# A change to a kernel

A Trainium2 kernel in raw Bass. Each change is traced through the code before it is run; then its result is given, and at the end why.

## The inputs

From the reference program:

~~~python
kernel_name = 'mk_xattn_ffn_d2_seqx_r4_b618c0'
~~~

The reference program's inputs, by name, type and shape:

~~~text
x: float32 [4, 1024, 256]
ctx_768: float32 [4, 77, 192]
mask_BxS2_bk0: bool [4, 77]
L0_xattn_ln_x_g: float32 [192]
L0_xattn_ln_x_b: float32 [192]
L0_xattn_ln_l_g: float32 [256]
L0_xattn_ln_l_b: float32 [256]
L0_xattn_qn_g: float32 [64]
L0_xattn_kn_g: float32 [64]
L0_xattn_Wq: float32 [256, 256]
L0_xattn_Wkv: float32 [512, 192]
L0_xattn_Wlkv: float32 [512, 256]
L0_xattn_Wo: float32 [256, 256]
L0_xattn_bo: float32 [256]
L0_ffn_clip_x: float32 [1]
L0_ffn_clip_down: float32 [1]
L0_ffn_w_gate: float32 [704, 256]
L0_ffn_w_up: float32 [704, 256]
L0_ffn_w_down: float32 [256, 704]
L1_xattn_Wq: float32 [256, 256]
L1_xattn_bq: float32 [256]
L1_xattn_Wk: float32 [192, 256]
L1_xattn_bk: float32 [256]
L1_xattn_Wv: float32 [192, 256]
L1_xattn_bv: float32 [256]
L1_xattn_Wo: float32 [256, 256]
L1_xattn_bo: float32 [256]
L1_ffn_Wg: float32 [256, 8]
L1_ffn_bg: float32 [8]
L1_ffn_Wt: float32 [256, 1]
L1_ffn_bt: float32 [1]
L1_ffn_W1: float32 [8, 256, 1024]
L1_ffn_b1: float32 [8, 1024]
L1_ffn_W2: float32 [8, 1024, 256]
L1_ffn_b2: float32 [8, 256]
~~~

## The kernel

This version passes the check below. Parts that the changes do not touch are left out, as marked.

~~~python
from contextlib import ExitStack
import concourse.bass as bass
from concourse import mybir
F32 = mybir.dt.float32
F32R = mybir.dt.float32r
BF16 = mybir.dt.bfloat16
ALU = mybir.AluOpType
ACT = mybir.ActivationFunctionType
AX = mybir.AxisListType
RMAX = bass.bass_isa.ReduceOp.max
ds = bass.ds
P = 128
B, S, D = 4, 1024, 256
T = B * S // P
TB = S // P
KD = D // P
C, DC = 77, 192
DC1 = DC - P
H0, E0 = 4, 64
KOFF = 80
NKEY = KOFF + S
NK = 1 + TB
# ... lines 23 to 29 left out
CH = 512
TC = CH // P
NCH = B * S // CH
# ... lines 33 to 38 left out
class Link:
    def __init__(self, eng, sem, base=0):
        self.eng, self.sem, self.base, self.n = eng, sem, base, 0
    def __call__(self, ins):
        ins.then_inc(self.sem, 1)
        self.n += 1
        self.eng.wait_ge(self.sem, self.base + self.n)
    def turn(self, base):
        self.base, self.n = base, 0
class Core:
    def __init__(self, nc, ctx):
        self.nc, self.ctx = nc, ctx
        self.psum = ctx.enter_context(nc.psum_tensor("psum", [P, 8, 512], F32))
# ... lines 52 to 57 stand in the diff
    act.wait_ge(k.s_taken, n + 1)
    act.activation(k.taken[:], k.ones[0:1, 0:1], ACT.Copy).then_inc(k.s_taken, 1)
def f32(ap):
    return ap.bitcast(F32)
def row_on_all(vec, n=P):
    return vec.partition_broadcast(n)
def norm_stats(dve, link, k, rows, ntiles, width, tile_of, mean, var, raw, tmp):
    for t in range(ntiles):
        dve.bn_stats(raw[0:rows, t, :], tile_of(t)).then_inc(link.sem, 1)
        link.n += 1
    dve.wait_ge(link.sem, link.base + link.n)
    col = lambda i: raw[0:rows, 0:ntiles, i]
    link(dve.tensor_tensor(tmp[0:rows, 0:ntiles], col(1), col(4), ALU.add))
    link(dve.tensor_scalar(mean, tmp[0:rows, 0:ntiles], 0.5, None, ALU.mult))
    link(dve.tensor_tensor(tmp[0:rows, 0:ntiles], col(1), col(4), ALU.subtract))
    link(dve.scalar_tensor_tensor(tmp[0:rows, 0:ntiles], tmp[0:rows, 0:ntiles], 0.25,
                                  tmp[0:rows, 0:ntiles], ALU.mult, ALU.mult))
    link(dve.tensor_tensor(var, col(2), col(5), ALU.add))
    link(dve.scalar_tensor_tensor(var, var, 1.0 / width, tmp[0:rows, 0:ntiles], ALU.mult, ALU.add))
# ... lines 77 to 79 left out
def setup(k, a, ctxc, ctx0):
# ... lines 81 to 83 left out
    k.ones = k.sb("ones", [P, P])
# ... lines 85 to 94 left out
    k.s_store = k.sem("s_store")
    k.s_taken = k.sem("s_taken")
# ... lines 97 to 103 left out
    k.gam = k.sb("gam", [P, 2 * H0, E0], F32, ctx0)
# ... lines 105 to 107 left out
    ctx = ExitStack()
    Wq = k.sb("rWq", [P, 2, D], F32, ctx)
# ... lines 110 to 129 left out
    s_w = k.sem("s_w")
    s_small = k.sem("s_small")
    s_x = k.sem("s_x")
    s_ident = k.sem("s_ident")
    s_turned = k.sem("s_turned")
    s_hi = k.sem("s_hi")
    s_lo = k.sem("s_lo")
    s_dve = k.sem("s_dve0")
    s_pool = k.sem("s_pool0")
    s_var = k.sem("s_var0")
    NB = 4
    with nc.Block() as block:
# ... lines 142 to 152 left out
        def _(pool):
            link = Link(pool, s_pool)
            link(pool.memset(k.ident[:], 0.0))
            pool.affine_select(out=k.ident[:], in_=k.ident[:], compare_op=ALU.not_equal, fill=1.0,
                               base=0, pattern=[[-1, P]], channel_multiplier=1).then_inc(s_ident, 1)
# ... lines 158 to 170 left out
        def _(act):
# ... lines 172 to 174 left out
            for i, name in enumerate(("L0_xattn_ln_x_g", "L0_xattn_ln_x_b")):
# ... lines 176 to 185 left out
            for j, (src, dst, i, at) in enumerate(jobs):
                act.wait_ge(s_turned, j + 1)
                m, n = src.shape[1], src.shape[0]
                act.activation(dst["hi"][0:m, i, at:at + n], k.bank[j % NB][0:m, 0:n], ACT.Copy).then_inc(s_hi, 1)
        @block.tensor
        def _(pe):
            pe.wait_ge(s_w, 5 * 16)
            pe.wait_ge(s_ident, 1)
            for j, (src, dst, i, at) in enumerate(jobs):
                if j >= NB:
                    pe.wait_ge(s_lo, j - NB + 1)
                m, n = src.shape[1], src.shape[0]
                pe.transpose(k.bank[j % NB][0:m, 0:n], src, k.ident[0:n, 0:n]).then_inc(s_turned, 1)
        @block.vector
        def _(dve):
            link = Link(dve, s_dve)
# ... lines 202 to 204 left out
            dve.sem_inc(s_var, 1)
            dve.wait_ge(s_small, 11 * 16)
            link(dve.tensor_copy(k.gam[:, 0:H0, :], gr[:, 0:1, :].broadcast_to([P, H0, E0])))
            link(dve.tensor_copy(k.gam[:, H0:2 * H0, :], gr[:, 1:2, :].broadcast_to([P, H0, E0])))
            link(dve.tensor_scalar(k.gam[:, 0:H0, :], k.gam[:, 0:H0, :], float(E0) ** -0.5, None, ALU.mult))
            for dst, src in ((k.mask[:], mb[:]), (k.maskT[0:C, :], mbT[0:C, :])):
                link(dve.tensor_scalar(dst, src, -1.0, -MASKED, ALU.add, ALU.mult))
            for j, (src, dst, i, at) in enumerate(jobs):
                dve.wait_ge(s_hi, j + 1)
                m, n = src.shape[1], src.shape[0]
                dve.tensor_tensor(dst["lo"][0:m, i, at:at + n], k.bank[j % NB][0:m, 0:n],
                                  f32(dst["hi"][0:m, i, at:at + n]), ALU.subtract).then_inc(s_lo, 1)
            dve.wait_ge(s_x, B * 16)
            norm_stats(dve, link, k, P, T, D, lambda t: k.X[:, t, :], k.mean[:], k.var[:], k.bnraw, k.bntmp)
            dve.sem_inc(s_var, 1)
    ctx.close()
def latent_attention(k, ctx0):
    nc = k.nc
    ctx = ctx0
    sb = lambda name, shape, dt=F32: k.sb(name, shape, dt, ctx)
    N1 = NK
# ... lines 226 to 233 stand in the diff
    SQ = G[:].rearrange("p u h e -> p u (h e)")
    QAs = sb("QAs", [P, 2, H0, 2, E0], F32R)
    KAs = sb("KAs", [P, 2, H0, 2, E0], F32R)
    QBs = sb("QBs", [P, TB, H0, E0 + 2], F32R)
    QA = sb("QA", [P, H0, S], F32R)
    QB = sb("QB", [P, H0, S], F32R)
    KA = sb("KA", [P, H0, NKEY], F32R)
# ... lines 241 to 257 stand in the diff
        return 4 if h == 0 and t % 2 else 0
    with nc.Block() as block:
        @block.gpsimd
        def _(pool):
            link = Link(pool, s["init"])
# ... lines 263 to 269 stand in the diff
                    pool.tensor_tensor(rn[0:r, j, h0:], ss[0:r, j, h0:], k.mhalf[0:r, h0:2 * H0], ALU.pow)\
                        .then_inc(s["rn"], 1)
                for j in range(N1):
                    pool.wait_ge(s["G"], b * N1 + j + 1)
# ... lines 274 to 287 stand in the diff
            dve.wait_ge(s["init"], 3)
            dve.sem_inc(s["xadd"], 1)
            with dve.Fori(0, B) as b:
                link.turn(b * n_dve_turn)
                def z(j):
                    if j >= 2:
                        dve.wait_ge(s["turned"], b * N1 + j - 1)
                    if j < TB:
                        dve.tensor_scalar(Z[:, j % 2, :], k.X[:, ds(b * TB + j, 1), :].rearrange("p a d -> p (a d)"),
                                          k.mean[:, ds(b * TB + j, 1)], k.rstd[:, ds(b * TB + j, 1)],
                                          ALU.subtract, ALU.mult).then_inc(s["z"], 1)
                    else:
                        dve.tensor_scalar(Z[0:C, j % 2, 0:DC], k.CT[0:C, ds(b, 1), :].rearrange("p a d -> p (a d)"),
                                          k.cmean[0:C, ds(b, 1)], k.crstd[0:C, ds(b, 1)],
                                          ALU.subtract, ALU.mult).then_inc(s["z"], 1)
                def mean_squares(j):
                    r, h0 = (P, 0) if j < TB else (C, H0)
                    dve.wait_ge(s["sq"], b * N1 + j + 1)
                    link(dve.tensor_reduce(ss[0:r, j, h0:], SQ[0:r, j % 2, h0 * E0:].rearrange("p (h e) -> p h e", e=E0),
                                           AX.X, ALU.add))
                    dve.tensor_scalar(ss[0:r, j, h0:], ss[0:r, j, h0:], 1.0 / E0, 1e-16, ALU.mult, ALU.max)\
                        .then_inc(s["rnr"], 1)
                z(0)
                dve.tensor_copy(mcur[0:C, :], k.maskT[0:C, ds(b, 1)])
                z(1)
                for j in range(N1):
# ... lines 314 to 317 left out
                    parts = [(slice(0, P), slice(0, KD))] if j < TB else [(slice(0, P), 0), (slice(0, DC1), 1)]
                    for rows, kk in parts:
                        link(dve.tensor_copy(lnS["hi"][rows, j % 2, kk, 0:w], lnF[rows, j % 2, kk, 0:w]))
                        link(dve.tensor_tensor(lnS["lo"][rows, j % 2, kk, 0:w], lnF[rows, j % 2, kk, 0:w],
                                               f32(lnS["hi"][rows, j % 2, kk, 0:w]), ALU.subtract))
                    dve.sem_inc(s["split"], 1)
                    if j + 2 < N1:
                        z(j + 2)
                    if j >= 1:
                        mean_squares(j - 1)
                mean_squares(N1 - 1)
                dve.wait_ge(s["kept"], (b + 1) * N1)
                for j in range(N1 + 1):
                    if j < N1:
# ... lines 332 to 338 stand in the diff
                        i = j - 1
                        u = i % 2
                        dve.wait_ge(s["GF"], b * N1 + i + 1)
                        if i >= 2:
                            dve.wait_ge(s["kturned"], b * N1 + i - 1)
                            dve.wait_ge(s["qturned"], b * TB + i - 1)
                        r = slice(0, P) if i < TB else slice(0, C)
                        link(dve.tensor_copy(KAs[r, u, :, 0, :], G[r, u, H0:]))
                        if i < TB:
                            link(dve.tensor_copy(QAs[:, u], G[:, u, 0:H0].unsqueeze(2).broadcast_to([P, H0, 2, E0])))
                            dve.tensor_tensor(QBs[:, i, :, 0:E0], G[:, u, 0:H0], f32(QAs[:, u, :, 0, :]),
# ... lines 350 to 355 stand in the diff
                            n = b * H0 * TB + h * TB + t
                            u = t % 2
                            cb = coarse_banks(h, t)
                            dve.wait_ge(s["mm"], n + 1)
                            dve.tensor_tensor(mx[:, u, 0:C], bank[cb + 2][:, 0:C],
                                              k.mask[:, ds(b, 1), :].rearrange("p a c -> p (a c)"), ALU.add)
# ... lines 362 to 376 stand in the diff
                        dve.wait_ge(s["otf"], n + 1)
                        if t >= 2:
                            dve.wait_ge(s["yo"], n - 1)
                        link(dve.tensor_copy(OS["hi"][:, t % 2], OT[:, t % 2]))
                        dve.tensor_tensor(OS["lo"][:, t % 2], OT[:, t % 2], f32(OS["hi"][:, t % 2]),
                                          ALU.subtract).then_inc(s["osplit"], 1)
                    if t >= 1:
                        n = b * TB + t - 1
                        dve.wait_ge(s["yo"], n + 1)
                        dve.wait_ge(s["bo"], n + 1)
                        xt = k.X[:, ds(n, 1), :].rearrange("p a d -> p (a d)")
                        dve.tensor_tensor(xt, bank[2 + (t - 1) % 2][:, 0:D], xt, ALU.add).then_inc(s["xadd"], 1)
                assert link.n == n_dve_turn, link.n
        @block.scalar
        def _(act):
            act.wait_ge(s["init"], 3)
            with act.Fori(0, B) as b:
                def norm_out(j):
                    act.wait_ge(s["turned"], b * N1 + j + 1)
                    if j >= 2:
                        act.wait_ge(s["split"], b * N1 + j - 1)
                    w, gb = (P, k.lng) if j < TB else (C, k.lnc)
                    for kk in range(KD):
                        r = P if (j < TB or kk == 0) else DC1
                        i = act.activation(lnF[0:r, j % 2, kk, 0:w], bank[j % 2][0:r, kk * P:kk * P + w], ACT.Identity,
                                           bias=gb[0:r, 1, kk:kk + 1], scale=gb[0:r, 0, kk:kk + 1])
                    i.then_inc(s["lnF"], 1)
                norm_out(0)
                for j in range(N1):
                    if j + 1 < N1:
                        norm_out(j + 1)
                    act.wait_ge(s["proj"], b * N1 + j + 1)
                    if j >= 2:
                        act.wait_ge(s["rnr"], b * N1 + j - 1)
                    else:
                        act.wait_ge(s["xadd"], b * TB + 1)
# ... lines 413 to 419 stand in the diff
                for j in range(N1):
                    r = P if j < TB else C
                    o = off(0 if j == TB else j + 1)
                    act.wait_ge(s["kturned"], b * N1 + j + 1)
                    kb = bank[j % 2][:, :].rearrange("p (h t) -> p h t", t=P)
                    act.activation(KA[:, :, o:o + r], kb[:, :, 0:r], ACT.Copy)
                    act.activation(KB[0:E0, :, o:o + r], kb[0:E0, :, 0:r], ACT.Copy).then_inc(s["kst"], 1)
                    if j < TB:
                        act.wait_ge(s["qturned"], b * TB + j + 1)
                        act.activation(QA[:, :, j * P:(j + 1) * P],
                                       bank[2 + j % 2][:, :].rearrange("p (h t) -> p h t", t=P),
                                       ACT.Copy).then_inc(s["qst"], 1)
                def max_rows(h, half):
                    n = b * H0 * 2 + h * 2 + half
                    act.wait_ge(s["bturned"], n + 1)
                    act.activation(QB[0:E0 + 1, h, half * 512:(half + 1) * 512], bank[3][0:E0 + 1, :], ACT.Copy)\
# ... lines 436 to 458 stand in the diff
                    if t >= 2:
                        act.wait_ge(s["osplit"], n - 1)
                    act.activation(OT[:, t % 2].rearrange("p k t -> p (k t)"), bank[t % 2][:, 0:D], ACT.Copy)\
                        .then_inc(s["otf"], 1)
        @block.tensor
        def _(pe):
            pe.wait_ge(s["init"], 3)
            with pe.Fori(0, B) as b:
                pe.wait_ge(s["xadd"], b * TB + 1)
                def turn(j):
                    pe.wait_ge(s["z"], b * N1 + j + 1)
                    if j >= 2:
                        pe.wait_ge(s["lnF"], b * N1 + j - 1)
                    r, w = (P, D) if j < TB else (C, DC)
                    for kk in range(KD):
                        m = min(w, (kk + 1) * P) - kk * P
                        i = pe.transpose(bank[j % 2][0:m, kk * P:kk * P + r], Z[0:r, j % 2, kk * P:kk * P + m],
                                         k.ident[0:r, 0:r])
                    i.then_inc(s["turned"], 1)
                turn(0)
                for j in range(N1):
                    if j + 1 < N1:
                        turn(j + 1)
                    pe.wait_ge(s["split"], b * N1 + j + 1)
                    if j >= 2:
                        pe.wait_ge(s["kept"], b * N1 + j - 1)
# ... lines 485 to 500 left out
                pe.wait_ge(s["kept"], (b + 1) * N1)
                for j in range(N1):
# ... lines 503 to 506 left out
                    for h in range(H0):
                        i = pe.transpose(bank[j % 2][:, h * P:h * P + r],
                                         f32(KAs[0:r, j % 2, h]).rearrange("p a e -> p (a e)"), k.ident[0:r, 0:r])
                    i.then_inc(s["kturned"], 1)
                    if j < TB:
                        if j >= 2:
                            pe.wait_ge(s["qst"], b * TB + j - 1)
                        for h in range(H0):
                            i = pe.transpose(bank[2 + j % 2][:, h * P:(h + 1) * P],
                                             f32(QAs[:, j % 2, h]).rearrange("p a e -> p (a e)"), k.ident[:])
# ... lines 517 to 519 left out
                def coarse(h, t):
                    n = b * H0 * TB + h * TB + t
                    cb = coarse_banks(h, t)
                    if h:
                        pe.wait_ge(s["mneg"], n)
                    elif t >= 2:
                        pe.wait_ge(s["mneg"], n - 1)
                    for c, (k0, k1) in enumerate(((KOFF, KOFF + 512), (KOFF + 512, NKEY), (0, C + 1))):
                        i = pe.matmul(bank[cb + c][:, 0:k1 - k0], QA[:, h, t * P:(t + 1) * P], KA[:, h, k0:k1],
                                      start=True, stop=True)
                    i.then_inc(s["mm"], 1)
                def shift_rows(h, half):
                    n = b * H0 * TB + h * TB + half * TC
                    pe.wait_ge(s["mneg"], n + TC)
                    if h or half:
                        pe.wait_ge(s["bst"], b * H0 * 2 + h * 2 + half)
                    for t in range(TC):
# ... lines 537 to 551 stand in the diff
                    if h or q:
                        pe.wait_ge(s["on"], n)
                    for t in range(TC):
                        i = pe.transpose(bank[7][:, t * 66:t * 66 + E0 + 1], OU[0:E0 + 1, q, t * P:(t + 1) * P],
                                         k.ident[0:E0 + 1, 0:E0 + 1])
                    i.then_inc(s["oturned"], 1)
                for t in range(TB):
# ... lines 559 to 590 stand in the diff
                        n = b * TB + t
                        if t >= 2:
                            pe.wait_ge(s["otf"], n - 1)
                        for kk in range(KD):
                            i = pe.transpose(bank[t % 2][:, kk * P:(kk + 1) * P], O[:, t, kk * P:(kk + 1) * P], k.ident[:])
                        i.then_inc(s["o2turned"], 1)
                    if t >= 1:
                        n, u = b * TB + t - 1, (t - 1) % 2
                        pe.wait_ge(s["osplit"], n + 1)
                        if t >= 3:
                            pe.wait_ge(s["xadd"], n)
                        m = 0
                        for x, y in (("hi", "hi"), ("hi", "lo"), ("lo", "hi")):
                            for kk in range(KD):
                                i = pe.matmul(bank[2 + u][:, 0:D], OS[x][:, u, kk, :], k.WO[y][:, kk, :],
# ... lines 606 to 613 stand in the diff
    norm_stats(dve, link, k, P, TB, D, lambda t: k.X[:, b * TB + t, :], k.mean[:, sl], k.var[:, sl],
               k.bnraw[:, sl], k.bntmp[:, sl])
    dve.sem_inc(s_stat, 1)
def x_rstd(k, pool, link, s_stat, s_rstd, b):
    pool.wait_ge(s_stat, b + 1)
    sl = slice(b * TB, (b + 1) * TB)
    inverse_root(pool, link, k.rstd[:, sl], k.var[:, sl], k.mhalf[:, 0:TB])
    pool.sem_inc(s_rstd, 1)
def z_chunk(k, dve, Zbuf, n, sem):
    for t in range(TC):
        i = dve.tensor_scalar(Zbuf[:, t, :], k.X[:, ds(n * TC + t, 1), :].rearrange("p a d -> p (a d)"),
                              k.mean[:, ds(n * TC + t, 1)], k.rstd[:, ds(n * TC + t, 1)],
                              ALU.subtract, ALU.mult)
    i.then_inc(sem, 1)
def turn_chunk(k, pe, Zbuf, b0, sem):
# ... lines 629 to 631 left out
    i.then_inc(sem, 1)
def round_clip(dve, link, t, inverse):
    link(dve.tensor_scalar(t, t, inverse, MAGIC, ALU.mult, ALU.add))
    return dve.tensor_scalar(t, t, MAGIC + QMAX, MAGIC - QMAX - 1.0, ALU.min, ALU.max)
def quantised_ffn(k, a, ctx):
    nc = k.nc
    sb = lambda name, shape, dt=F32: k.sb(name, shape, dt, ctx)
    bank = k.bank
    yT = sb("yT", [P, KD, B * S])
    xq = sb("xq", [P, KD, B * S], BF16)
    H = sb("H", [P, J0, B * S])
    Hq = xq[:].rearrange("p k t -> p (k t)")[:, 0:2 * J0 * CH].rearrange("p (u j t) -> p u j t", u=2, j=J0)
    Zc = sb("Zc", [P, 2, TC, D])
    SG = yT[:, 0, 0:3 * CH].rearrange("p (u t) -> p u t", u=3)
# ... lines 646 to 654 left out
    sc = sb("sc", [P, 16])
# ... lines 656 to 661 left out
    s = {n: k.sem(f"f_{n}") for n in ("padded w clip stat rstd wint diag sbc wturned wkept z zt yt ymaxed ymaxall sig scaled "
                                      "rounded whole gate silu up hmaxed hmaxall hscaled hround hwhole down y added "
                                      "dve pool").split()}
# ... lines 665 to 673 left out
    with nc.Block() as block:
        @block.sync
        def _(sp):
# ... lines 677 to 681 left out
            sp.dma_start(sc[:, 0:1], row_on_all(a["L0_ffn_clip_x"])).then_inc(s["clip"], 16)
            sp.dma_start(sc[:, 1:2], row_on_all(a["L0_ffn_clip_down"])).then_inc(s["clip"], 16)
        @block.gpsimd
        def _(pool):
            link = Link(pool, s["pool"])
            pool.sem_inc(s["added"], 2)
# ... lines 688 to 693 left out
            pool.partition_all_reduce(sc[:, 5:6], sc[:, 4:5], P, RMAX).then_inc(s["ymaxall"], 1)
            pool.wait_ge(s["hmaxed"], NCH + 1)
            pool.partition_all_reduce(sc[:, 9:10], sc[:, 8:9], P, RMAX).then_inc(s["hmaxall"], 1)
# ... lines 697 to 704 left out
        def _(dve):
            link = Link(dve, s["dve"])
            dve.sem_inc(s["up"], 3)
            dve.sem_inc(s["y"], 2)
# ... lines 709 to 742 left out
            dve.tensor_reduce(sc[:, 4:5], ymax[:], AX.X, ALU.max).then_inc(s["ymaxed"], 1)
# ... lines 744 to 751 left out
            dve.sem_inc(s["scaled"], 1)
            for n in range(NCH):
                round_clip(dve, link, yT[:, :, n * CH:(n + 1) * CH], sc[:, 7:8]).then_inc(s["rounded"], 1)
# ... lines 755 to 766 left out
            dve.tensor_reduce(sc[:, 8:9], hmax[:], AX.X, ALU.max).then_inc(s["hmaxed"], 1)
# ... lines 768 to 771 left out
            def round_h(n):
                round_clip(dve, link, H[:, :, ds(n * CH, CH)], sc[:, 11:12]).then_inc(s["hround"], 1)
            def scale_out(n, u):
                dve.wait_ge(s["down"], n + 1 + 2)
                dve.wait_ge(s["added"], n + 1)
                dve.tensor_tensor(Zc[:, u], k.psum[:, 4 * u:4 * u + 4, 0:D],
                                  sbc[:].unsqueeze(1).broadcast_to([P, TC, D]), ALU.mult).then_inc(s["y"], 1)
            round_h(0)
            round_h(1)
            base = link.n
# ... lines 782 to 790 left out
        def _(act):
            act.wait_ge(s["clip"], 2 * 16)
            act.activation(sc[:, 2:4], sc[:, 0:2], ACT.Exp, scale=-1.0).then_inc(s["sig"], 1)
            act.wait_ge(s["padded"], 1)
            for j, (_, src, dst) in enumerate(jobs):
                act.wait_ge(s["wturned"], j + 1)
                m, n = src.shape[1], src.shape[0]
                act.activation(dst, bank[j % 4][0:m, 0:n], ACT.Copy).then_inc(s["wkept"], 1)
            for n in range(NCH):
                act.wait_ge(s["zt"], n + 1)
                b0 = 2 * (n % 2)
                act.activation(yT[:, :, n * CH:(n + 1) * CH], k.psum[:, b0:b0 + 2, :], ACT.Copy).then_inc(s["yt"], 1)
# ... lines 803 to 807 left out
            act.sem_inc(k.s_taken, 1)
# ... lines 809 to 823 left out
        def _(pe):
            pe.sem_inc(s["down"], 2)
# ... lines 826 to 863 left out
def context_attention(k, a, ctx):
    nc = k.nc
    sb = lambda name, shape, dt=F32: k.sb(name, shape, dt, ctx)
    bank = k.bank
# ... lines 868 to 870 left out
    EW = 32
    AG = P // EW
# ... lines 873 to 876 left out
    bo = sb("bo1", [P, D])
# ... lines 878 to 894 left out
    OU = sb("OU1", [P, AG, CH])
# ... lines 896 to 905 left out
    s = {n: k.sem(f"d_{n}") for n in ("w small stat rstd wsplit hm kps kf ksplit km vps v1 mean meank fb fbk z zt zhi zlo "
                                      "qps qf qs sc clip mx sub ex vc pt ptk av ou ot on o2 ohi olo yo dl naned nanall "
                                      "sel added dve pool act c").split()}
    with nc.Block() as block:
        @block.sync
        def _(sp):
# ... lines 912 to 922 left out
            sp.dma_start(bo[:], row_on_all(a["L1_xattn_bo"])).then_inc(s["small"], 16)
        @block.gpsimd
        def _(pool):
# ... lines 926 to 944 left out
            def batch_v(n, b):
                pool.wait_ge(s["ou"], n * AG + 1)
# ... lines 947 to 950 left out
            def batch_k(b):
# ... lines 952 to 957 left out
                pool.sem_inc(s["km"], 1)
# ... lines 959 to 961 left out
            base = link.n
# ... lines 963 to 978 left out
        def _(dve):
# ... lines 980 to 985 left out
            for n in "kvqo":
                for r, kk in ((P, 0), (DC1 if n in "kv" else P, 1)):
                    link(dve.tensor_copy(W[n]["hi"][0:r, kk, :], raw[n][0:r, kk, :]))
                    dve.tensor_tensor(W[n]["lo"][0:r, kk, :], raw[n][0:r, kk, :], f32(W[n]["hi"][0:r, kk, :]),
                                      ALU.subtract).then_inc(s["wsplit"], 1)
# ... lines 991 to 994 left out
            dve.sem_inc(s["ksplit"], 1)
# ... lines 996 to 1000 left out
            for b in range(B):
                dve.wait_ge(s["mean"], b + 1)
                link(dve.tensor_copy(VM[:, b], bank[b % 2][:, 0:D].rearrange("p (k q) -> p k q", k=KD)))
                dve.sem_inc(s["meank"], 1)
                dve.wait_ge(s["fb"], b + 1)
                dve.tensor_tensor(FB[:, b, :], bank[2 + b % 2][:, 0:D], bo[:], ALU.add).then_inc(s["fbk"], 1)
# ... lines 1007 to 1011 left out
            def split_z(n):
                dve.wait_ge(s["zhi"], n + 1)
                dve.tensor_tensor(zS["lo"][:], k.psum[:, 0:2, :], f32(zS["hi"][:]), ALU.subtract).then_inc(s["zlo"], 1)
            def split_q(n):
                dve.wait_ge(s["qf"], n * KD + KD)
                link(dve.tensor_copy(qS["hi"][:], qF[:]))
                dve.tensor_tensor(qS["lo"][:], qF[:], f32(qS["hi"][:]), ALU.subtract).then_inc(s["qs"], 1)
            def scores(n, u, t):
                for g in range(NG):
                    dve.wait_ge(s["sc"], n * TC * NG + t * NG + g + 1)
# ... lines 1022 to 1026 left out
            def norm_out(n, t):
                dve.wait_ge(s["ot"], n * TC + t + 1)
                ov = obank[t][:].rearrange("p (h e) -> p h e", e=EW)
                link(dve.reciprocal(rd[:, t, :].unsqueeze(2), ov[:, :, E1:E1 + 1]))
                dve.tensor_tensor(OO[:, t].rearrange("p (h e) -> p h e", e=E1), ov[:, :, 0:E1],
                                  rd[:, t, :].unsqueeze(2).broadcast_to([P, H1, E1]), ALU.mult).then_inc(s["on"], 1)
            def split_out(n, t):
                dve.wait_ge(s["ohi"], n * TC + t + 1)
                dve.tensor_tensor(oS["lo"][:, t].rearrange("p k q -> p (k q)"), obank[t][:, 0:D],
                                  f32(oS["hi"][:, t]).rearrange("p k q -> p (k q)"), ALU.subtract).then_inc(s["olo"], 1)
            def keep_out(n, t):
                dve.wait_ge(s["yo"], n * TC + t + 1)
                dve.tensor_tensor(DL[:, ds(n * TC + t, 1), :].rearrange("p a d -> p (a d)"), obank[t][:, 0:D], bo[:],
                                  ALU.add).then_inc(s["dl"], 1)
            def turn(na, ua, nb, nx):
                if nx is not None:
                    stage_z(nx)
                if na is not None:
                    for t in range(TC):
                        scores(na, ua, t)
                if nx is not None:
                    split_z(nx)
                if nb is not None:
                    for t in range(TC):
                        norm_out(nb, t)
                    for t in range(TC):
                        split_out(nb, t)
                if nx is not None:
                    split_q(nx)
                if nb is not None:
                    for t in range(TC):
                        keep_out(nb, t)
            turn(None, None, None, 0)
            turn(0, 0, None, 1)
            base = link.n
# ... lines 1062 to 1076 left out
            for i, b in enumerate(BATCHES):
                dve.copy_predicated(DL[:, b * TB:(b + 1) * TB, :],
                                    nani[:, 0:1].unsqueeze(2).broadcast_to([P, TB, D]),
                                    FB[:, b:b + 1, :].broadcast_to([P, TB, D])).then_inc(s["sel"], 1)
# ... lines 1081 to 1086 left out
        def _(act):
# ... lines 1088 to 1094 left out
            def split_z(n):
                act.wait_ge(s["zt"], n + 1)
                act.activation(zS["hi"][:], k.psum[:, 0:2, :], ACT.Copy).then_inc(s["zhi"], 1)
# ... lines 1098 to 1104 left out
            def weights(n, u, t):
                act.wait_ge(s["sub"], n * TC + t + 1)
                act.activation(PS[:, u * TC + t, :], PS[:, u * TC + t, :], ACT.Exp).then_inc(s["ex"], 1)
            def head(n, h):
                act.wait_ge(s["pt"], n * H1 + h + 1)
                act.activation(PT[0:C, h % 2, :], bank[4 + h % 2][0:C, :], ACT.Copy).then_inc(s["ptk"], 1)
                if h % AG == AG - 1:
                    act.wait_ge(s["av"], n * H1 + h + 1)
                    act.activation(OU[:, h // AG, :], bank[6][:], ACT.Copy).then_inc(s["ou"], 1)
# ... lines 1114 to 1117 left out
            def turn(na, ua, nb, nx):
                for t in range(TC):
                    if nb is not None:
                        for h in range(t * 4, t * 4 + 4):
                            head(nb, h)
                    if na is not None and t:
                        weights(na, ua, t - 1)
                if nx is not None:
                    split_z(nx)
                if na is not None:
                    weights(na, ua, TC - 1)
                if nb is not None:
                    for t in range(TC):
                        split_out(nb, t)
                if nx is not None:
                    keep_q(nx)
# ... lines 1134 to 1141 left out
        def _(pe):
# ... lines 1143 to 1180 left out
            pe.sem_inc(s["ptk"], 1)
            pe.sem_inc(s["ou"], 1)
            pe.sem_inc(s["dl"], 1)
# ... lines 1184 to 1198 left out
            def scores(n, b, t, g):
# ... lines 1200 to 1210 left out
                i.then_inc(s["sc"], 1)
            def turn_head(n, u, h):
                if h == 0:
                    pe.wait_ge(s["ex"], n * TC + TC)
# ... lines 1215 to 1220 left out
            def weigh(n, b, h):
                pe.wait_ge(s["ptk"], n * H1 + h + 2)
                if h == 0:
                    pe.wait_ge(s["vc"], b + 1)
                if h % AG == 0:
                    pe.wait_ge(s["ou"], n * AG + h // AG + 1)
                o = EW * (h % AG)
                pe.matmul(bank[6][o:o + EW, :], Vc[0:C, h, :], PT[0:C, h % 2, :], start=True, stop=True)\
                    .then_inc(s["av"], 1)
            def turn_out(n, t):
                pe.wait_ge(s["ou"], n * AG + AG + 1)
                for g in range(AG):
                    i = pe.transpose(obank[t][:, g * P:(g + 1) * P], OU[:, g, t * P:(t + 1) * P], k.ident[:])
                i.then_inc(s["ot"], 1)
            def turn_back(n, t):
                pe.wait_ge(s["on"], n * TC + t + 1)
# ... lines 1237 to 1239 left out
            def project_out(n, t):
# ... lines 1241 to 1247 left out
                i.then_inc(s["yo"], 1)
            def turn(na, ba, nb, bb, ub, nx):
                for t in range(TC):
                    for g in range(NG):
                        if na is not None:
                            scores(na, ba, t, g)
                        if nb is not None:
                            for h in range(t * 4 + g * 2, t * 4 + g * 2 + 2):
                                turn_head(nb, ub, h)
                                if h:
                                    weigh(nb, bb, h - 1)
                if nb is not None:
                    weigh(nb, bb, H1 - 1)
                if nx is not None:
                    turn_z(nx)
                if nb is not None:
                    for t in range(TC):
                        turn_out(nb, t)
                    for t in range(TC):
                        turn_back(nb, t)
                if nx is not None:
                    project(nx)
                if nb is not None:
                    for t in range(TC):
                        project_out(nb, t)
# ... lines 1273 to 1279 left out
def routed_ffn(k, a, ctx):
    nc = k.nc
    sb = lambda name, shape, dt=F32: k.sb(name, shape, dt, ctx)
    bank = k.bank
# ... lines 1284 to 1300 left out
    LAG = 2
    GT = hF
    b2 = ZE[:].rearrange("p u t d -> p (u t d)").rearrange("p (e d) -> p e d", e=NE)
    s = {n: k.sem(f"e_{n}") for n in ("small stat rstd pad wg z zt zhi zlo gps gt gtt lk routed b2 biased "
                                      "raw rawfree w mm1 h hs mm2 acc dve pool").split()}
    PAIRS = (("hi", "hi"), ("hi", "lo"), ("lo", "hi"))
    with nc.Block() as block:
# ... lines 1308 to 1328 left out
        def _(pool):
# ... lines 1330 to 1332 left out
            pool.sem_inc(s["rawfree"], 1)
            def split_expert(e, u):
                for i, W in enumerate((W1, W2)):
# ... lines 1336 to 1345 left out
                    pool.tensor_tensor(lo, raw[:], f32(hi), ALU.subtract).then_inc(s["w"], 1)
                    pool.wait_ge(s["w"], e * 2 + i + 1)
                    pool.sem_inc(s["rawfree"], 1)
# ... lines 1349 to 1351 left out
            base = link.n
# ... lines 1353 to 1357 left out
        def _(dve):
            link = Link(dve, s["dve"])
            dve.sem_inc(s["acc"], 2 * NCH * TC)
            dve.sem_inc(s["hs"], 2)
# ... lines 1362 to 1365 left out
            dve.tensor_tensor(WgS["lo"][:], Wg[:], f32(WgS["hi"][:]), ALU.subtract).then_inc(s["wg"], 1)
# ... lines 1367 to 1388 left out
            dve.sem_inc(s["routed"], 1)
# ... lines 1390 to 1404 left out
            def split_h(n, f):
# ... lines 1406 to 1409 left out
                dve.tensor_tensor(hS["lo"][:, f % 4, :], hF[:, f % 2, :], f32(hS["hi"][:, f % 4, :]),
                                  ALU.subtract).then_inc(s["hs"], 1)
# ... lines 1412 to 1439 left out
            base = link.n
# ... lines 1441 to 1448 left out
        def _(act):
            act.sem_inc(s["h"], 4)
# ... lines 1451 to 1462 left out
            act.activation(L[:, :, NE:NE + 1], L[:, :, NE:NE + 1], ACT.Exp, scale=-1.0).then_inc(s["gt"], 1)
            def expert(e, u):
                act.wait_ge(s["w"], e * 2 + 1)
                with act.Fori(0, NCH) as c:
                    n = e * NCH + c
                    for f in range(F1):
# ... lines 1469 to 1471 left out
                        act.activation(hF[:, f % 2, :], bank[4 + f % 4][:], ACT.Gelu_apprx_tanh,
                                       bias=b1c[:, u, f:f + 1]).then_inc(s["h"], 1)
# ... lines 1474 to 1477 left out
        def _(pe):
            pe.wait_ge(s["wg"], 1)
            def turn(n):
                pe.wait_ge(s["z"], n + 1)
                if n >= 2:
                    pe.wait_ge(s["zlo"], n - 1)
                turn_chunk(k, pe, ZE[:, n % 2], 2 * (n % 2), s["zt"])
# ... lines 1485 to 1538 left out
            pe.sem_inc(s["mm2"], 4)
# ... lines 1540 to 1555 left out
def store(k, out):
    nc = k.nc
    with nc.Block() as block:
        @block.sync
        def _(sp):
            ov = out.rearrange("b (t p) n -> p (b t) n", p=P)
            for b in range(B):
                sp.dma_start(ov[:, b * TB:(b + 1) * TB, :], k.X[:, b * TB:(b + 1) * TB, :]).then_inc(k.s_store, 16)
# ... lines 1564 to 1596 left out
~~~

## The check

Each version is built for the chip and then run in the instruction-level simulator with its race detector on. The run must end, and the outputs must be finite and agree with the reference within bounds. A version can fail by a data race, a semaphore race, a deadlock, NaN or inf, wrong values, a read of memory that it has not written, or a refusal by the build. The simulator fills memory that was never written with NaN and refuses most reads of bytes that still belong to an earlier tile.

## Change 1, to the kernel above

~~~diff
--- before.py
+++ after.py
@@ -52,6 +52,10 @@
         self.bank = [self.psum[:, i, :] for i in range(8)]
     def sb(self, name, shape, dt=F32, ctx=None):
         return (ctx or self.ctx).enter_context(self.nc.sbuf_tensor(name, shape, dt))
+    def sb_twice(self, first, second, ctx):
+        with ExitStack() as early:
+            early_one = self.sb(*first, early)
+        return early_one, self.sb(*second, ctx)
     def sem(self, name):
         return self.ctx.enter_context(self.nc.semaphore(name))
 def take_wait(k, act, n):
@@ -226,8 +230,10 @@
     Z = sb("Z", [P, 2, D])
     lnF = sb("lnF", [P, 2, KD, P])
     lnS = {x: sb(f"ln_{x}", [P, 2, KD, P], F32R) for x in ("hi", "lo")}
-    QK = sb("QK", [P, N1, 2 * H0, E0])
-    V = sb("V", [P, NK, H0, E0 + 2])
+    QK1 = sb("QK1", [P, TB // 2, 2 * H0, E0])
+    QK2, VL = k.sb_twice(("QK2", [P, N1 - TB // 2, 2 * H0, E0], F32), ("VL", [P, (N1 - TB // 2) * 2 * D], F32R), ctx)
+    VL = VL[:, 0:NK * H0 * (E0 + 2)].rearrange("p (k h e) -> p k h e", k=NK, h=H0)
+    V, VH = k.sb_twice(("V", [P, NK, H0, E0 + 2], F32), ("VH", [P, NK, H0, E0 + 2], F32R), ctx)
     ss = sb("ss", [P, N1, 2 * H0])
     rn = sb("rn", [P, N1, 2 * H0])
     G = sb("G", [P, 2, 2 * H0, E0])
@@ -241,17 +247,23 @@
     KB = sb("KB", [P, H0, NKEY], F32R)
     mx = sb("mx", [P, 2, C + 1])
     mcur = sb("mcur", [P, 1])
-    PR = sb("PR", [P, 3, 512])
+    PH = sb("PH", [P, 4, CH], F32R)
+    PR = G[:].rearrange("p u h e -> p u (h e)")
+    PL = [x[:, i].rearrange("p h a e -> p (h a e)") for x in (QAs, KAs) for i in range(2)]
     OU = sb("OU", [P, 2, 512])
     rden = sb("rden", [P, 2, TC])
-    O = QK[:, 0:TB // 2].rearrange("p n h e -> p (n h e)").rearrange("p (t d) -> p t d", d=D)
+    O = QK1[:].rearrange("p n h e -> p (n h e)").rearrange("p (t d) -> p t d", d=D)
     OT, OS = lnF, lnS
+    def QK(j):
+        return QK1[:, j] if j < TB // 2 else QK2[:, j - TB // 2]
     names = ("z turned lnF split proj kept sq rnr rn G GF stacked kturned qturned kst qst "
-             "mm mxd mneg bturned bst sc ex av ou oturned on o2turned otf osplit yo xadd dve pool bo init").split()
+             "mm mxd mneg bturned bst sc ex pl vs av ou oturned on o2turned otf osplit yo xadd dve pool bo init").split()
     s = {n: k.sem(f"a_{n}") for n in names}
     bank = k.bank
     nq = S // CH
     NU = nq * NK
+    NB = H0 * NU
+    LAG = 3
     def off(kt):
         return 0 if kt == 0 else KOFF + (kt - 1) * P
     def coarse_banks(h, t):
@@ -263,7 +275,9 @@
             link(pool.memset(f32(KA[:, :, C:KOFF]), 0.0))
             link(pool.memset(f32(KB[E0:E0 + 1, :, :]), 1.0))
             link(pool.memset(V[:, :, :, E0:E0 + 1], 1.0))
+            link = Link(pool, s["pool"])
             with pool.Fori(0, B) as b:
+                link.turn(b * 6)
                 for j in range(N1):
                     pool.wait_ge(s["rnr"], b * N1 + j + 1)
                     r, h0 = (P, 0) if j < TB else (C, H0)
@@ -274,14 +288,31 @@
                     if j >= 2:
                         pool.wait_ge(s["stacked"], b * N1 + j - 1)
                     if j < TB:
-                        pool.tensor_tensor(G[:, j % 2], QK[:, j], k.gam[:], ALU.mult).then_inc(s["GF"], 1)
+                        pool.tensor_tensor(G[:, j % 2], QK(j), k.gam[:], ALU.mult).then_inc(s["GF"], 1)
                     else:
-                        pool.tensor_tensor(G[0:C, j % 2, H0:], QK[0:C, j, H0:], k.gam[0:C, H0:], ALU.mult)\
+                        pool.tensor_tensor(G[0:C, j % 2, H0:], QK(j)[0:C, H0:], k.gam[0:C, H0:], ALU.mult)\
                             .then_inc(s["GF"], 1)
+                pool.wait_ge(s["kept"], (b + 1) * N1)
+                pool.wait_ge(s["GF"], (b + 1) * N1)
+                for i, (r, kt) in enumerate(((C, slice(0, 1)), (P, slice(1, NK)))):
+                    v, vh, vl = (x[0:r, kt, :, 0:E0 + 1].rearrange("p k h e -> p (k h) e") for x in (V, VH, VL))
+                    one = k.ones[0:r, 0:1].unsqueeze(2).broadcast_to([r, (1 if i == 0 else TB) * H0, E0 + 1])
+                    link(pool.tensor_tensor(vl, v, one, ALU.mult))
+                    link(pool.tensor_tensor(vl, v, f32(vl), ALU.subtract))
+                    link(pool.tensor_tensor(vh, v, one, ALU.mult))
+                pool.sem_inc(s["vs"], 1)
                 pool.wait_ge(s["z"], (b + 1) * N1)
                 for t in range(TB):
                     xt = k.X[:, ds(b * TB + t, 1), :]
                     pool.tensor_tensor(xt, xt, k.bo0[:].unsqueeze(1), ALU.add).then_inc(s["bo"], 1)
+                for m in range(NB):
+                    n = b * NB + m
+                    pool.wait_ge(s["ex"], n + 1)
+                    if m >= 4:
+                        pool.wait_ge(s["av"], n - 3)
+                    r = C if m % NK == 0 else P
+                    pool.tensor_tensor(PL[m % 4][0:r, :], PR[0:r, m % 2, :], f32(PH[0:r, m % 4, :]), ALU.subtract)\
+                        .then_inc(s["pl"], 1)
         @block.vector
         def _(dve):
             link = Link(dve, s["dve"])
@@ -332,7 +363,7 @@
                         r, h = (slice(0, P), slice(0, 2 * H0)) if j < TB else (slice(0, C), slice(H0, 2 * H0))
                         nh = h.stop - h.start
                         dve.wait_ge(s["rn"], b * N1 + j + 1)
-                        dve.tensor_tensor(QK[r, j, h], QK[r, j, h],
+                        dve.tensor_tensor(QK(j)[r, h], QK(j)[r, h],
                                           rn[r, j, h].unsqueeze(2).broadcast_to([r.stop, nh, E0]),
                                           ALU.mult).then_inc(s["G"], 1)
                     if j >= 1:
@@ -350,6 +381,14 @@
                                               ALU.subtract)
                         dve.tensor_tensor(KAs[r, u, :, 1, :], G[r, u, H0:], f32(KAs[r, u, :, 0, :]),
                                           ALU.subtract).then_inc(s["stacked"], 1)
+                def norm_out(h, q):
+                    n = b * H0 * nq + h * nq + q
+                    dve.wait_ge(s["oturned"], n + 1)
+                    ov = bank[7][:, 0:TC * 66].rearrange("p (t e) -> p t e", e=66)
+                    link(dve.reciprocal(rden[:, q, :].unsqueeze(2), ov[:, :, E0:E0 + 1]))
+                    dve.tensor_tensor(O[:, q * TC:(q + 1) * TC, h * E0:(h + 1) * E0], ov[:, :, 0:E0],
+                                      rden[:, q, :].unsqueeze(2).broadcast_to([P, TC, E0]), ALU.mult)\
+                        .then_inc(s["on"], 1)
                 for h in range(H0 + 1):
                     for t in range(TB):
                         if h < H0:
@@ -362,15 +401,11 @@
                             link(dve.tensor_reduce(mx[:, u, C:C + 1], k.psum[:, cb:cb + 2, :], AX.XY, ALU.max))
                             dve.tensor_reduce(QBs[:, t, h, E0:E0 + 1], mx[:, u, :], AX.X, ALU.max, negate=True)\
                                 .then_inc(s["mneg"], 1)
-                        if h > 0 and t in (5, 7):
-                            q = (t - 5) // 2
-                            n = b * H0 * nq + (h - 1) * nq + q
-                            dve.wait_ge(s["oturned"], n + 1)
-                            ov = bank[7][:, 0:TC * 66].rearrange("p (t e) -> p t e", e=66)
-                            link(dve.reciprocal(rden[:, q, :].unsqueeze(2), ov[:, :, E0:E0 + 1]))
-                            dve.tensor_tensor(O[:, q * TC:(q + 1) * TC, (h - 1) * E0:h * E0], ov[:, :, 0:E0],
-                                              rden[:, q, :].unsqueeze(2).broadcast_to([P, TC, E0]),
-                                              ALU.mult).then_inc(s["on"], 1)
+                        if h > 0 and t == TB - 1:
+                            norm_out(h - 1, 0)
+                        if h > 1 and t == TC - 1:
+                            norm_out(h - 2, 1)
+                norm_out(H0 - 1, 1)
                 for t in range(TB + 1):
                     if t < TB:
                         n = b * TB + t
@@ -413,7 +448,7 @@
                     r, c = (P, 0) if j < TB else (C, H0)
                     qk = bank[2 + j % 2][0:r, c * E0:]
                     act.activation(SQ[0:r, j % 2, c * E0:], qk, ACT.Square).then_inc(s["sq"], 1)
-                    act.activation(QK[0:r, j, c:].rearrange("p h e -> p (h e)"), qk, ACT.Copy)
+                    act.activation(QK(j)[0:r, c:].rearrange("p h e -> p (h e)"), qk, ACT.Copy)
                     act.activation(V[0:r, 0 if j == TB else j + 1, :, 0:E0],
                                    bank[4 + j % 2][0:r, 0:D].rearrange("p (h e) -> p h e", e=E0),
                                    ACT.Copy).then_inc(s["kept"], 1)
@@ -436,23 +471,25 @@
                         .then_inc(s["bst"], 1)
                 max_rows(0, 0)
                 max_rows(0, 1)
-                for h in range(H0):
-                    for u in range(NU):
-                        n = b * H0 * NU + h * NU + u
-                        q, kt = divmod(u, NK)
+                for m in range(NB + LAG):
+                    n = b * NB + m
+                    h, u = divmod(m, NU)
+                    if m < NB:
                         act.wait_ge(s["sc"], n + 1)
-                        if h or u >= 3:
-                            act.wait_ge(s["av"], n - 2)
-                        r = C if kt == 0 else P
-                        bias = {"bias": mcur[0:C, :]} if kt == 0 else {}
-                        act.activation(PR[0:r, n_mod3(h, u), :], bank[4 + u % 2][0:r, :], ACT.Exp, **bias)\
-                            .then_inc(s["ex"], 1)
+                        if m >= 2:
+                            act.wait_ge(s["pl"], n - 1)
+                        if m >= 4:
+                            act.wait_ge(s["av"], n - 3)
+                        r = C if u % NK == 0 else P
+                        bias = {"bias": mcur[0:C, :]} if u % NK == 0 else {}
+                        act.activation(PR[0:r, m % 2, :], bank[4 + m % 2][0:r, :], ACT.Exp, **bias)
+                        act.activation(PH[0:r, m % 4, :], bank[4 + m % 2][0:r, :], ACT.Exp, **bias).then_inc(s["ex"], 1)
                         if h + 1 < H0 and u in (NU // 2 + 1, NU - 1):
                             max_rows(h + 1, 0 if u < NU - 1 else 1)
-                        if kt == NK - 1:
-                            m = b * H0 * nq + h * nq + q
-                            act.wait_ge(s["av"], n + 1)
-                            act.activation(OU[0:E0 + 1, q, :], bank[6][0:E0 + 1, :], ACT.Copy).then_inc(s["ou"], 1)
+                    if m >= LAG and (m - LAG) % NK == NK - 1:
+                        q = (m - LAG) // NK % nq
+                        act.wait_ge(s["av"], n - LAG + 1)
+                        act.activation(OU[0:E0 + 1, q, :], bank[6][0:E0 + 1, :], ACT.Copy).then_inc(s["ou"], 1)
                 for t in range(TB):
                     n = b * TB + t
                     act.wait_ge(s["o2turned"], n + 1)
@@ -537,15 +574,21 @@
                         i = pe.transpose(bank[3][0:E0 + 1, t * P:(t + 1) * P],
                                          f32(QBs[:, half * TC + t, h, 0:E0 + 1]), k.ident[:])
                     i.then_inc(s["bturned"], 1)
-                def weigh(h, u):
-                    n = b * H0 * NU + h * NU + u
-                    q, kt = divmod(u, NK)
-                    pe.wait_ge(s["ex"], n + 1)
-                    if kt == 0 and (h or q):
-                        pe.wait_ge(s["ou"], b * H0 * nq + h * nq + q)
+                def weigh(m):
+                    n = b * NB + m
+                    h, u = divmod(m, NU)
+                    kt = u % NK
+                    pe.wait_ge(s["pl"], n + 1)
+                    if m == 0:
+                        pe.wait_ge(s["vs"], b + 1)
+                    elif kt == 0:
+                        pe.wait_ge(s["ou"], b * H0 * nq + m // NK)
                     r = C if kt == 0 else P
-                    pe.matmul(bank[6][0:E0 + 1, :], V[0:r, kt, h, 0:E0 + 1], PR[0:r, n_mod3(h, u), :],
-                              start=kt == 0, stop=kt == NK - 1).then_inc(s["av"], 1)
+                    high, low = PH[0:r, m % 4, :], PL[m % 4][0:r, :]
+                    for i, (v, w) in enumerate(((VH, high), (VL, high), (VH, low))):
+                        mm = pe.matmul(bank[6][0:E0 + 1, :], v[0:r, kt, h, 0:E0 + 1], w,
+                                       start=kt == 0 and i == 0, stop=kt == NK - 1 and i == 2)
+                    mm.then_inc(s["av"], 1)
                 def turn_out(h, q):
                     n = b * H0 * nq + h * nq + q
                     pe.wait_ge(s["ou"], n + 1)
@@ -559,32 +602,32 @@
                     coarse(0, t)
                 shift_rows(0, 0)
                 shift_rows(0, 1)
-                for h in range(H0):
-                    for u in range(NU):
-                        n = b * H0 * NU + h * NU + u
-                        q, kt = divmod(u, NK)
+                for m in range(NB + LAG + 2):
+                    n = b * NB + m
+                    h, u = divmod(m, NU)
+                    q, kt = divmod(u, NK)
+                    if m < NB:
                         o, r = off(kt), (C if kt == 0 else P)
                         if kt == 0:
                             pe.wait_ge(s["bst"], b * H0 * 2 + h * 2 + q + 1)
-                        if h or u >= 2:
+                        if m >= 2:
                             pe.wait_ge(s["ex"], n - 1)
-                        sc = bank[4 + u % 2][0:r, :]
+                        sc = bank[4 + m % 2][0:r, :]
                         pe.matmul(sc, KA[:, h, o:o + r], QA[:, h, q * CH:(q + 1) * CH],
                                   start=True, stop=False)
                         pe.matmul(sc, KB[0:E0 + 1, h, o:o + r], QB[0:E0 + 1, h, q * CH:(q + 1) * CH],
                                   start=False, stop=True).then_inc(s["sc"], 1)
-                        if u >= 1:
-                            weigh(h, u - 1)
-                        if h + 1 < H0 and u % 2 == 0 and u // 2 < TB:
+                    if LAG <= m < NB + LAG:
+                        weigh(m - LAG)
+                    if h + 1 < H0:
+                        if u % 2 == 0 and u // 2 < TB:
                             coarse(h + 1, u // 2)
-                        if h + 1 < H0 and u == NU // 2:
+                        if u == NU // 2:
                             shift_rows(h + 1, 0)
-                        if u == NK + 1:
-                            turn_out(h, 0)
-                    if h + 1 < H0:
-                        shift_rows(h + 1, 1)
-                    weigh(h, NU - 1)
-                    turn_out(h, 1)
+                        if u == NU - 1:
+                            shift_rows(h + 1, 1)
+                    if m >= LAG + 2 and (m - LAG - 2) % NK == NK - 1:
+                        turn_out(*divmod((m - LAG - 2) // NK, nq))
                 pe.wait_ge(s["on"], (b + 1) * H0 * nq)
                 for t in range(TB + 1):
                     if t < TB:
@@ -606,8 +649,6 @@
                                               start=m == 0, stop=m == 5)
                                 m += 1
                         i.then_inc(s["yo"], 1)
-def n_mod3(h, u):
-    return (h * (S // CH) * NK + u) % 3
 n_dve_turn = (TB * 3 + 5) + (TB * 2 + 1) + H0 * TB + H0 * (S // CH) + TB
 def x_stats(k, dve, link, s_stat, b):
     sl = slice(b * TB, (b + 1) * TB)
~~~

### Trace

1. Hunks in order.
   - `sb_twice` allocates a first tensor, leaves its context, then allocates a second.
   - QK becomes QK1 (4 tiles) and QK2 (5 tiles). VL goes over QK2, and VH over V.
   - PR becomes a view of G (2 slots). PH is new (4 slots, F32R). PL is four views of QAs/KAs. O sits on QK1. Semaphores `pl` and `vs` are new, with NB and LAG=3.
   - GpSimd gets a link on `pool`, a split of V, and a loop of NB low parts.
   - VectorE indexes QK(j), and `norm_out` moves.
   - ScalarE does two exps per unit, with the OU copy lagging.
   - TensorE issues three F32R matmuls per unit into bank 6, and its loop is flattened. `n_mod3` is removed.

2. Shapes. N1 = NK = 9 and TB//2 = 4, so QK2 is 5·512·4 = 10240 bytes and VL is 2560·4 = 10240 bytes. The view uses 9·4·66 = 2376 elements, which fits. V and VH have equal shapes. QK1 holds 2048 elements = 8·256 for O. G per slot is 8·64 = 512, and QAs[:, i] is 4·2·64 = 512. Growth is PH 8192 minus old PR 6144 = 2048 bytes per partition. The total cannot be formed from the printed lines. If the second allocation landed elsewhere, values would still hold, since every user has its own name.

3. Who writes VH, VL, PH and PL before TensorE reads them? GpSimd does, over `(C, slice(0, 1))` and `(P, slice(1, NK))`, columns 0:65. That is exactly what `v[0:r, kt, h, 0:E0 + 1]` reads. V columns 0:64 come from ScalarE's `kept`, and column 64 from the init memset. In place, `vh` keeps column 64 at 1.0, so the next batch still finds ones, and VL there is 0. F32R outputs on GpSimd's `tensor_tensor` also occur in `split_expert`, and all operands are in SBUF, with no PSUM involved. The stationary width is 65; the score matmul already takes an F32R stationary of r = 77, so an odd count there is accepted. Moving width is 512. The fill of `k.ones` is in lines left out.

4. V split ordering. `link.turn(b * 6)` and three links in each of two passes give 6 per batch: batch 0 waits 1..6, batch 1 waits 7..12. No other printed use of `pool` exists in this section. Each step waits for the one before, as the Trainium skill's GPSIMD page wants where cores could differ. Does VL overwrite QK2 while it is needed? `pool.wait_ge(s["GF"], (b + 1) * N1)` covers the last GpSimd reads, and each GF followed VectorE's G. ScalarE's QK2 writes are covered by `kept`. Closed. `vs` follows the last link wait, and weigh(0) waits b+1.

5. G reused as PR. Exp 0 waits sc, which follows all `kturned`, which follow `stacked`, so VectorE's G reads are over. For m≥2, `pl >= n-1` means unit m-2 has been subtracted, so slot m%2 is free. Next batch, ScalarE's SQ write for j<2 waits `xadd >= b*TB+1`, with one initial increment, so every xadd of the earlier batch is in. Those follow yo, on, all av and all pl. Closed.

6. Two exps, one increment. The PR exp carries none, and the PH exp carries `ex`. ScalarE is strict FIFO per the Trainium skill's PSUM page, and the increment fires on completion, so `ex` covers both. Bank 4+m%2 is rewritten by TensorE only after `ex >= n-1`, that is unit m-2 with both reads done.

7. PH and PL slots m%4. At m=4, ScalarE waits av ≥ n-3, so weigh(0) is complete; `pl >= n-1` covers GpSimd's read of PH. GpSimd waits the same av before writing PL[0]. For m<4 PL sits on QAs/KAs: TensorE's transposes of them precede sc 0, and VectorE's reads precede `mneg`, which TensorE waited for. Next batch, VectorE writes KAs only after waiting the last yo. Closed.

8. Deadlock, first trips. TensorE m=0,1 issue scores. m=2 waits ex≥1. m=3 waits ex≥2, then weigh(0) waits pl≥1. GpSimd reaches its loop after `z`, `bo` and `vs`, all produced earlier. ScalarE m=4 needs sc 4, pl≥3 and av≥1; weigh(0) was issued at TensorE m=3. General trip: unit m on ScalarE/GpSimd needs weigh(m-4), issued at TensorE m-1. No cycle.

9. Bank 6 turns. Group 0 ends with weigh(8) at m=11. ScalarE at m=11 does exp 11, waits av≥9 and copies OU. TensorE at m=12 runs weigh(9), waiting ou≥1. Exp 11 needs only sc 11, pl 9 units-deep and av≥8, all earlier. For m==0 in a later batch no ou wait stands; the last OU copy precedes oturned and xadd, and coarse(0, odd) on banks 4..6 is closed by `mneg` in shift_rows. Start is set only at kt 0, i 0; stop at kt 8, i 2. Interleaved scores, coarse and transposes use banks 4-5, 0-2, 3 and 7, so no zero region is shared.

10. VectorE's `norm_out` order: (0,0) after coarse(1,7); (0,1) after (2,3); (1,0) after (2,7); and so on, with (3,1) last: eight in index order. turn_out group g is at m=9g+13.
    - Group 0 at 13, with coarse(1,7) issued at 14: fine.
    - Group 1 at 22 waits on≥1, available after 14. norm_out(0,1) comes after coarse(2,3), at m=24, and needs group 1 (22).
    - Group 2 at 31 waits on≥2, given after 24.
    - Group 3 at 40 waits on≥3, given after coarse(2,7) at 32.
    - Group 5 at 58, group 6 at 67 and group 7 at 76 need no coarse. The range ends at 76 (NB+5 = 77).

    Links stay 8 per batch, so `n_dve_turn` holds.

11. shift_rows(h+1,1) at u=17 waits four mneg from coarse up to u=14, and bst from ScalarE's max_rows at u=10. ScalarE's max_rows at u=17 waits that shift. TensorE m=18(h+1) waits only bst of half 0. The q=1 wait comes nine units later. Closed. OU[q] is rewritten two groups later, with av behind the earlier transposes on in-order TensorE.

12. Values. vh·ph + vl·ph + vh·pl drops only the low-low product. The denominator comes from the same ones column, so weights and sum agree. PR and PH use the same input and bias. Semaphores listed total about 156, under the 256 on the core, of which some are reserved.

13. Weighing. No unordered access, cycle or unwritten read was found. What remains open is space (+2048 bytes) and the builder's view of a tensor used after its context closed. The riskiest new access is PL over QAs/KAs, closed within a batch by the waits traced in step 7 and, across batches, by VectorE's yo waits. The forecast is a pass.

Verdict before the run: it passes the check (chance of passing: 85 in 100).

### Result

The version read memory that it had not written, or went out of bounds.

~~~text
RuntimeError: Attempt to read data for sbuf tensor V (id: 48) accessed memory that's potentially conflicting with
  - VH (line 54, 
~~~

## Trying a fix

The message, cut after "line 54", refuses a read of `V` (id 48) on bytes belonging to `VH`. Line 54 is the allocating line in `sb`, common to all tensors. `sb_twice` lays `VH` over `V`. In the first batch the link writing `vh` covers columns 0:65 under the name `VH`. In the next batch ScalarE rewrites only `0:E0` under `V`; column 64, set once by the init memset, stays `VH`'s, and the first read of `v` takes it. Step 3 argued from the value 1.0 alone. A repair must write column 64 through `V` in every batch, after the old `VH` readers and before the split; behind the `kept` wait both hold. `QK2` under `VL` has its read parts rewritten by ScalarE each batch, so needs nothing.

~~~diff
--- before.py
+++ after.py
@@ -278,5 +278,5 @@
             link = Link(pool, s["pool"])
             with pool.Fori(0, B) as b:
-                link.turn(b * 6)
+                link.turn(b * 7)
                 for j in range(N1):
                     pool.wait_ge(s["rnr"], b * N1 + j + 1)
@@ -295,4 +295,5 @@
                 pool.wait_ge(s["kept"], (b + 1) * N1)
                 pool.wait_ge(s["GF"], (b + 1) * N1)
+                link(pool.memset(V[:, :, :, E0:E0 + 1], 1.0))
                 for i, (r, kt) in enumerate(((C, slice(0, 1)), (P, slice(1, NK)))):
                     v, vh, vl = (x[0:r, kt, :, 0:E0 + 1].rearrange("p k h e -> p (k h) e") for x in (V, VH, VL))
~~~

Every byte of `V` that the split reads is then written under `V` in the same batch. `kept` follows ScalarE's `xadd` wait, hence the earlier batch's `yo` and `av`, so the memset meets no live reader. Seven links match `b * 7`, and no space is added. The remaining risk is the link that reads `v` and writes `vh` over the same bytes, or a fault further on that the stop hid. Chance of passing: 77 in 100.

The patched version passed the check.

The run confirms that rewriting column 64 through `V` in every batch satisfies the check; the patched version was not run on a chip. If `k.ones` holds 1.0, a guess at left-out lines, the memset puts 1.0 over 1.0: the check is quieted, at one more linked instruction per batch. "must write column 64 through `V`" is too strong: the split could instead read only columns 0:64 of `V`, provided that column 64 of `VH` and of `VL` is then written in another way under those names, since TensorE reads it there. "common to all tensors" is false: `psum` bypasses `sb`.

## Why change 1 failed

The rule is the check's own: most reads under one name of bytes last written under another are refused, whatever value they hold. Before the change `V` had its bytes to itself, so ones written once, before the loop, served every batch. If the left-out fill of `k.ones` is 1.0, the data were already right; by the code, only the checker objects.

The trace in hindsight. Step 3 went wrong at "so the next batch still finds ones". It followed the byte value and took a read of it through `V` to be allowed, although the check, as the message shows, refuses this read of bytes that belong to another tensor.

Step 2 used "every user has its own name" only to show that values hold if the second allocation lands elsewhere. It did not ask what the checker does when two names share bytes. Step 13 then ruled out an unwritten read and picked PL over QAs/KAs as the riskiest access. Those are views of the same tensors, so they carry no second name.

Some wording is wrong without deciding the case. Step 3 names GpSimd as the writer of PH, but ScalarE's second exp writes it. Step 9's "pl 9 units-deep" is loose: exp 11 waits `pl` for units 0 to 9, a count of 10 in batch 0. Step 10 says that group 5 at m=58 needs no coarse. It waits on≥5, and `norm_out(2, 0)` comes after coarse(3,7), issued at m=50; that is earlier than 58, so no cycle arises.

Step 4's order of VL after the readers of QK2 holds, and so does step 7's order across batches.

To carry over. When two tensors are laid over the same bytes, list for each range of bytes which name wrote it last before every read. In a loop, run the second trip too, above all for constants written once before the loop.
